# A change to a kernel

A Trainium2 kernel in Tile. Each change is traced through the code before it is run; then its result is given, and at the end why.

## The inputs

The reference program's inputs, by name, type and shape:

~~~text
x: float32 [16, 48, 48, 96]
L0_conv_in_proj_w: float32 [384, 96]
L0_conv_conv_w: float32 [3, 3, 1, 192]
L0_conv_conv_b: float32 [192]
L0_conv_x_proj_w: float32 [4, 38, 192]
L0_conv_dt_proj_w: float32 [4, 192, 6]
L0_conv_dt_proj_b: float32 [4, 192]
L0_conv_A_log: float32 [4, 192, 16]
L0_conv_Ds: float32 [4, 192]
L0_conv_out_proj_w: float32 [96, 192]
L0_conv_e1_w: float32 [384, 192]
L0_conv_e1_b: float32 [384]
L0_conv_bn1_g: float32 [384]
L0_conv_bn1_b: float32 [384]
L0_conv_bn1_m: float32 [384]
L0_conv_bn1_v: float32 [384]
L0_conv_e2_w: float32 [3, 3, 1, 384]
L0_conv_e2_b: float32 [384]
L0_conv_bn2_g: float32 [384]
L0_conv_bn2_b: float32 [384]
L0_conv_bn2_m: float32 [384]
L0_conv_bn2_v: float32 [384]
L0_conv_e3_w: float32 [96, 384]
L0_conv_e3_b: float32 [96]
L0_conv_se1_w: float32 [48, 96]
L0_conv_se1_b: float32 [48]
L0_conv_se2_w: float32 [96, 48]
L0_conv_se2_b: float32 [96]
L0_ffn_W1: float32 [384, 96]
L0_ffn_b1: float32 [384]
L0_ffn_W2: float32 [96, 384]
L0_ffn_b2: float32 [96]
L1_conv_in_proj_w: float32 [384, 96]
L1_conv_conv_w: float32 [192, 1, 3, 3]
L1_conv_conv_b: float32 [192]
L1_conv_x_proj_w: float32 [4, 38, 192]
L1_conv_dt_proj_w: float32 [4, 192, 6]
L1_conv_dt_proj_b: float32 [4, 192]
L1_conv_A_logs: float32 [768, 16]
L1_conv_Ds: float32 [768]
L1_conv_out_norm_g: float32 [192]
L1_conv_out_norm_b: float32 [192]
L1_conv_out_proj_w: float32 [96, 192]
L1_ffn_W1: float32 [384, 96]
L1_ffn_b1: float32 [384]
L1_ffn_W2: float32 [96, 384]
L1_ffn_b2: float32 [96]
~~~

## The kernel

This version passes the check below. Parts that the changes do not touch are left out, as marked.

~~~python
# ... lines 1 to 5 stand in the diff
from concourse import mybir
from concourse._compat import with_exitstack
# ... lines 8 to 14 stand in the diff
AX = mybir.AxisListType
NB = 16
HW = 48
L = HW * HW
DM = 96
DI = 192
NS = 16
DR = 6
NT = L // 128
HID = 384
PW = HW + 2
SUB = 384
CH = 2 * SUB
NCH = L // CH
ND = 32
NG = 4
GROUPS = NS // NG
STEPS = 2 * NCH * 12 * GROUPS
SHARE = (1, 0, 0, 0)
_P = np.arange(128)
KK = np.stack([np.zeros(128, int), (_P >= 64).astype(int), np.ones(128, int)])
DD = np.stack([_P, np.where(_P < 64, 128 + _P, _P), np.where(_P < 64, _P, 64 + _P)])
DB = 128 + _P % 64
class Pack:
    def __init__(self):
        self.at, self.n, self.parts = {}, 0, []
    def add(self, name, a):
        a = np.asarray(a)
        a = a.reshape(a.shape[0], -1)
        self.at[name] = (self.n, a.shape[1], a.shape[0])
        self.n += a.shape[1]
        self.parts.append(a)
    def array(self):
        out = np.zeros((128, self.n), np.float32)
        for (at, width, rows), a in zip(self.at.values(), self.parts):
            out[:rows, at : at + width] = a
        return out
def pack_scan(pk, t, in_proj_w, conv_w, conv_b, x_proj_w, dt_proj_w, dt_proj_b, a_log, ds, out_w):
# ... lines 53 to 55 left out
    pk.add(t + "wza", wt[:, DI : DI + 128])
    pk.add(t + "wzb", wt[:, DI + 128 :])
    pk.add(t + "cw", np.concatenate([conv_w[:128], conv_w[DB]], 1))
    pk.add(t + "cb", np.stack([conv_b[:128], conv_b[DB]], 1))
    wbc = np.zeros((128, 3, 4, NS, 2), np.float32)
    wdt = np.zeros((128, 3, 4, DR), np.float32)
    dtw = np.zeros((4, DR, 2, 3, 128), np.float32)
    vec = np.zeros((128, 2, 3), np.float32)
    dsv = np.zeros((128, 2, 3), np.float32)
    al = np.zeros((ND, NG, 2, 3, 4, GROUPS), np.float32)
    for pair in range(2):
        for j in range(3):
            k = 2 * pair + KK[j]
            rows = x_proj_w[k, :, DD[j]]
            for kk in range(2):
                on = KK[j] == kk
                wdt[on, j, 2 * pair + kk] = rows[on, :DR]
                wbc[on, j, 2 * pair + kk, :, 0] = rows[on, DR : DR + NS]
                wbc[on, j, 2 * pair + kk, :, 1] = rows[on, DR + NS :]
                dtw[2 * pair + kk, :, pair, j, on] = dt_proj_w[k, DD[j]][on]
            vec[:, pair, j] = dt_proj_b[k, DD[j]]
            dsv[:, pair, j] = ds[k, DD[j]]
            rates = a_log[k, DD[j]].reshape(4, ND, GROUPS, NG)
            al[:, :, pair, j] = rates.transpose(1, 3, 0, 2)
    pk.add(t + "wbc", wbc)
    pk.add(t + "wdt", wdt)
    pk.add(t + "dtw", dtw.reshape(4 * DR, -1))
    pk.add(t + "dtb", vec)
    pk.add(t + "ds", dsv)
# ... lines 85 to 89 left out
def folds():
    f = np.zeros((ND, NG, 4, 4, ND), np.float32)
    for i in range(4):
        for d in range(ND):
# ... lines 94 to 96 left out
    return ap.rearrange("p (q f) -> p q f", f=SUB)
def img(ap, w=HW):
    return ap.rearrange("p (h w) -> p h w", w=w)
def swapped(ap):
    return ap.rearrange("p (w h) -> p h w", h=HW)
NQ = L // SUB
PQ = SUB // HW
TQ = SUB // 128
class Net:
    def __init__(self, ctx, tc, wpack, at, b2, ffw):
        self.tc, self.nc = tc, tc.nc
        nc = self.nc
        pool = lambda name, **kw: ctx.enter_context(tc.tile_pool(name=name, **kw))
        self.const = pool("const", bufs=1)
        self.dram = pool("dram", bufs=1, space=bass.MemoryType.DRAM)
        self.small = pool("small", bufs=2)
# ... lines 113 to 120 stand in the diff
        self.w = self.const.tile([128, wpack.shape[1]], F32, name="wpack_sb")
        self.at = at
        half = wpack.shape[1] // 2
        nc.sync.dma_start(self.w[:, :half], wpack[:, :half])
        nc.scalar.dma_start(self.w[:, half:], wpack[:, half:])
        self.ident = self.const.tile([128, 128], F32, name="ident")
        make_identity(nc, self.ident)
        self.ones = self.const.tile([128, 128], F32, name="ones")
        nc.vector.memset(self.ones, 1.0)
        self.eps = {}
        for e in (1e-6, 1e-5):
            self.eps[e] = self.const.tile([128, 1], F32, name=f"eps{len(self.eps)}")
            nc.vector.memset(self.eps[e], e)
        self.a, self.skip = {}, {}
        for t in ("l0", "l1"):
            a = self.const.tile([128, 2 * 12 * GROUPS], F32, name=t + "_a")
            nc.scalar.activation(a, self.get(t + "al"), AF.Exp)
# ... lines 138 to 140 left out
            dv = self.get(t + "ds")
# ... lines 142 to 146 left out
        for t, bias in (("bn1", "e1b"), ("bn2", "e2b")):
            s = self.const.tile([128, 3], F32, name=t + "_s")
            nc.scalar.activation(s, self.get(t + "v"), AF.Sqrt, bias=self.eps[1e-5])
            nc.vector.reciprocal(s, s)
            nc.vector.tensor_tensor(s, s, self.get(t + "g"), ALU.mult)
            b = self.const.tile([128, 3], F32, name=t + "_b")
            nc.vector.tensor_tensor(b, self.get(bias), self.get(t + "m"), ALU.subtract)
            nc.vector.tensor_tensor(b, b, s, ALU.mult)
            nc.vector.tensor_tensor(b, b, self.get(t + "b"), ALU.add)
            self.bn[t] = (s, b)
        self.ow1 = {}
        for v, name in (("g", "ong"), ("b", "onb")):
            for i, half in enumerate("ab"):
                n = (128, 64)[i]
                o = self.const.tile([n, DM], F32, name=f"ow{half}{v}")
                nc.vector.tensor_scalar_mul(o, self.get("l1ow" + half), self.get(name)[:n, i : i + 1])
                self.ow1[v, half] = o
        self.ff = {}
        for i, t in enumerate(("l0", "l1")):
            st = self.bigt([128, HID + 3 * DM], "st")
            nc.sync.dma_start(st, ffw[:, i])
            w8 = self.const.tile([128, HID + 3 * DM], F8, name=t + "_w8")
            nc.vector.tensor_copy(w8, st, saturate=False)
            b8 = self.small.tile([128, 3], F8, name="b8")
            nc.vector.tensor_copy(b8, self.get(t + "b1"), saturate=False)
            b1 = self.const.tile([128, 3], F32, name=t + "_b1")
            nc.vector.tensor_copy(b1, b8)
            b2s = self.small.tile([128, DM], F32, name="b2s")
            nc.scalar.dma_start(b2s, b2[i : i + 1, :].broadcast_to([128, DM]))
            b28 = self.small.tile([128, DM], F8, name="b28")
            nc.vector.tensor_copy(b28, b2s, saturate=False)
            b2q = self.const.tile([128, DM], F16, name=t + "_b2")
            nc.vector.tensor_copy(b2q, b28)
            self.ff[t] = (w8, b1, b2q)
        self.taps = {}
        for name, w, at in (
# ... lines 183 to 189 left out
        ):
            dg = self.one.tile([128, 9, 128], F32, name="dg")
            for k in range(9):
                nc.vector.tensor_scalar_mul(dg[:, k, :], self.ident, self.get(w)[:, at + k : at + k + 1])
            d = self.dram.tile([128, 9 * 128], F32, name="taps_" + name)
            nc.sync.dma_start(d, dg.rearrange("p k m -> p (k m)"))
            self.taps[name] = d
        self.s = []
        for i in range(2):
            d = lambda name, shape: self.dram.tile(shape, F32, name=f"{name}_{i}")
            self.s.append(
                {
                    "x": d("x", [128, NT * DM]),
                    "xt": d("xt", [DM, L]),
                    "u": [d(f"u{j}", [128, L]) for j in range(3)],
                    "y": [d(f"y{j}", [128, L]) for j in range(3)],
                    "bc": d("bc", [4 * NS, NCH * 2 * CH]),
# ... lines 207 to 213 stand in the diff
    def bigt(self, shape, name, dt=F32):
# ... lines 215 to 252 stand in the diff
        p = self.bigt([128, PW * PW], name)
        nc.gpsimd.memset(p[:, : PW + 1], 0.0)
        sides = p[:, PW - 1 : PW - 1 + PW * (PW - 1)].rearrange("p (r w) -> p r w", w=PW)
        nc.gpsimd.memset(sides[:, :, 0:2], 0.0)
        nc.gpsimd.memset(p[:, PW * (PW - 1) :], 0.0)
# ... lines 258 to 268 stand in the diff
                nc.tensor.matmul(
                    img(o[:, :SUB]),
                    lhsT=dg[:, k, :],
                    rhs=img(p, PW)[:, PQ * q + i : PQ * q + i + PQ, j : j + HW],
# ... lines 273 to 315 stand in the diff
                    nc.scalar.activation(
                        swapped(u[2][64:])[:, PQ * q : PQ * q + PQ, :],
                        img(o[64:, :SUB]),
# ... lines 319 to 422 stand in the diff
                        lhsT=self.skip[t][:, j, :] if pair == 0 else self.ident,
                        rhs=first[:, q * SUB : (q + 1) * SUB],
# ... lines 425 to 492 stand in the diff
        s1, b1 = self.bn["bn1"]
# ... lines 494 to 547 stand in the diff
                for k, (y, w) in enumerate(terms):
                    nc.tensor.matmul(
                        o[:, i * DM : (i + 1) * DM],
                        lhsT=y[:, at : at + 128],
                        rhs=w,
# ... lines 553 to 558 stand in the diff
                nc.vector.tensor_tensor(xq, o[:, : TQ * DM], xq, ALU.add)
            else:
                for i in range(TQ):
                    at = TQ * q + i
                    nc.vector.scalar_tensor_tensor(
                        xq[:, i, :],
                        o[:, i * DM : (i + 1) * DM],
                        scale[:, at : at + 1],
                        xq[:, i, :],
# ... lines 568 to 590 stand in the diff
                nc.tensor.matmul(
                    o[:, i : i + 1],
                    lhsT=sq[:, i * 128 : (i + 1) * 128],
                    rhs=self.ones[: sq.shape[0], 0:1],
                    start=(k == 0),
# ... lines 596 to 603 stand in the diff
    def feed_forward(self, t, x):
        nc = self.nc
# ... lines 606 to 657 stand in the diff
        yield from self.before("l1", s, x)
    def final(self, i, out):
        nc, s = self.nc, self.s[i]
        ya, yb = yield from self.merge(s)
# ... lines 662 to 684 stand in the diff
    net = Net(ctx, tc, wpack, at, b2, ffw)
# ... lines 686 to 704 stand in the diff
        ("l0", i["L0_conv_conv_w"].reshape(9, DI).T, "A_log", "Ds"),
        ("l1", i["L1_conv_conv_w"].reshape(DI, 9), "A_logs", "Ds"),
    ):
        g = lambda n: i[f"L{t[1]}_conv_{n}"]
        pack_scan(
            pk,
            t,
            g("in_proj_w"),
            cw,
            g("conv_b"),
            g("x_proj_w"),
            g("dt_proj_w"),
            g("dt_proj_b"),
            g(al).reshape(4, DI, NS),
            g(ds).reshape(4, DI),
            g("out_proj_w"),
        )
        pk.add(t + "b1", cols(i[f"L{t[1]}_ffn_b1"]))
    g = lambda n: i[f"L0_conv_{n}"]
    for t in ("bn1", "bn2"):
        for v in "gbmv":
            pk.add(t + v, cols(g(f"{t}_{v}")))
    pk.add("e1b", cols(g("e1_b")))
    pk.add("e2b", cols(g("e2_b")))
    pk.add("e1a", g("e1_w").T[:128])
    pk.add("e1c", g("e1_w").T[128:])
    pk.add("e2w", g("e2_w").reshape(9, 3, 128).transpose(2, 1, 0))
    pk.add("e3w", g("e3_w").T.reshape(3, 128, DM).transpose(1, 0, 2))
# ... lines 733 to 741 left out
    for k in range(2):
        ffw[:DM, k, :HID] = i[f"L{k}_ffn_W1"].T
        ffw[:, k, HID:] = i[f"L{k}_ffn_W2"].T.reshape(3, 128, DM).transpose(1, 0, 2).reshape(128, 3 * DM)
    b2 = np.stack([i["L0_ffn_b2"], i["L1_ffn_b2"]])
    return pk, ffw, b2
def kernel(**inputs):
    import concourse.bacc as bacc
    from concourse.bass_utils import run_bass_kernel_spmd
    i = {k: np.asarray(v) for k, v in inputs.items()}
    pk, ffw, b2 = packed(i)
    x = np.ascontiguousarray(i["x"]).reshape(NB, L, DM)
    arrays = {
        "in_x_dram": x,
        "in_wpack_dram": pk.array(),
        "in_b2_dram": b2,
        "in_ffw_dram": ffw,
        "in_fold_dram": folds(),
    }
    nc = bacc.Bacc("TRN2", target_bir_lowering=False, num_devices=1)
    ap = {
        n: nc.dram_tensor(n, a.shape, mybir.dt.from_np(a.dtype), kind="ExternalInput").ap()
        for n, a in arrays.items()
    }
    out = nc.dram_tensor("out_0_dram", (NB, L, DM), F32, kind="ExternalOutput").ap()
    with tile.TileContext(nc) as tc:
        metaformer_kernel(
# ... lines 768 to 770 left out
            pk.at,
# ... lines 772 to 777 left out
    return r.results[0]["out_0_dram"].reshape(NB, HW, HW, DM)
~~~

## The check

Each version is built for the chip and then run in the instruction-level simulator with its race detector on. The run must end, and the outputs must be finite and agree with the reference within bounds. A version can fail by a data race, a semaphore race, a deadlock, NaN or inf, wrong values, a read of memory that it has not written, or a refusal by the build. The simulator fills memory that was never written with NaN and refuses most reads of bytes that still belong to an earlier tile. Tile gives a tile its slot at its first write; tiles of one tag take their slots in the order in which the code first writes them, while other ready work may be reordered; a deadlock over slots is found when the kernel is built. The race detector takes semaphore waits and drains, with what follows from them, as order. Queue order serves between TensorE's matmuls and transposes, except in the row-tile case below; on another engine it does not order a compute instruction's write after an earlier compute instruction's read, whatever the distance. It also counts as data races, when nothing orders them, two engines on one PSUM bank and 32-partition quadrant, reads included; two matmuls from different row tiles of one tiling mode into one bank and quadrant; and two Pool instructions in which different Q7 cores both read or both write the same 16 partitions, the cores being counted from each operand's start partition. A wait on an engine's compute instruction covers its earlier compute instructions. Most reads of SBUF or PSUM bytes last written under another tensor's name are refused, padding included.

## Change 1, to the kernel above

~~~diff
--- before.py
+++ after.py
@@ -1,5 +1,7 @@
+import collections
+import inspect
+import itertools
 from contextlib import ExitStack
-import ml_dtypes
 import numpy as np
 import concourse.bass as bass
 import concourse.tile as tile
@@ -8,7 +10,6 @@
 from concourse.masks import make_identity
 F32 = mybir.dt.float32
 F16 = mybir.dt.float16
-BF16 = mybir.dt.bfloat16
 F8 = mybir.dt.float8e5
 AF = mybir.ActivationFunctionType
 ALU = mybir.AluOpType
@@ -113,8 +114,7 @@
         self.sw = pool("sw", bufs=2)
         self.ps = pool("ps", bufs=2, space=bass.MemoryType.PSUM)
         self.psy = pool("psy", bufs=1, space=bass.MemoryType.PSUM)
-        self.xp = pool("xp", bufs=1)
-        self.big = pool("big", bufs=5)
+        self.big = pool("big", bufs=6)
         self.one = pool("one", bufs=1)
         self.work = pool("work", bufs=2)
         self.pq = pool("pq", bufs=2, space=bass.MemoryType.PSUM)
@@ -207,7 +207,6 @@
                     "dd": {(p, j): d(f"dd{p}{j}", [128, NCH * 2 * CH]) for p in range(2) for j in range(3)},
                 }
             )
-        self.turn = 0
     def get(self, name):
         at, width, rows = self.at[name]
         return self.w[:rows, at : at + width]
@@ -215,38 +214,81 @@
         return self.big.tile(shape, dt, name=name, tag="big")
     def pst(self, name="pst"):
         return self.pq.tile([128, 512], F32, name=name, tag="pq")
+    def piped(self, n, weight, *stages):
+        vals = [None] * n
+        for t in range(n + len(stages) - 1):
+            for k in reversed(range(len(stages))):
+                q = t - k
+                if 0 <= q < n:
+                    r = stages[k](q, vals[q])
+                    if inspect.isgenerator(r):
+                        r = yield from r
+                    vals[q] = r
+            yield weight if t < n else 1
+    def columns(self, weight, put, *terms):
+        nc = self.nc
+        def product(q, _):
+            o = self.pst()
+            for k, (w, y) in enumerate(terms):
+                nc.tensor.matmul(
+                    o[: w.shape[1], :SUB],
+                    lhsT=w,
+                    rhs=y[:, q * SUB : (q + 1) * SUB],
+                    start=(k == 0),
+                    stop=(k == len(terms) - 1),
+                )
+            return o
+        yield from self.piped(NQ, weight, product, put)
     def norm(self, x, eps):
         nc = self.nc
+        third = NT // 3
+        wide = [128, third, DM]
         m = self.small.tile([128, NT], F32, name="m")
         nc.vector.tensor_reduce(m, x, AX.X, ALU.add)
         nc.vector.tensor_scalar_mul(m, m, 1.0 / DM)
+        yield 3
         xm = self.bigt([128, NT, DM], "xm")
-        nc.gpsimd.tensor_tensor(xm, x, m.unsqueeze(2).broadcast_to([128, NT, DM]), ALU.subtract)
-        yield 6
+        for i in range(3):
+            at = slice(i * third, (i + 1) * third)
+            nc.gpsimd.tensor_tensor(
+                xm[:, at], x[:, at], m[:, at].unsqueeze(2).broadcast_to(wide), ALU.subtract
+            )
+            yield 2
+        yield 3
         sq = self.bigt([128, NT, DM], "sq")
         nc.scalar.activation(sq, xm, AF.Square)
+        yield 4
         s = self.small.tile([128, NT], F32, name="s")
         nc.vector.tensor_reduce(s, sq, AX.X, ALU.add)
-        yield 2
+        yield 3
         nc.scalar.activation(s, s, AF.Sqrt, bias=self.eps[eps], scale=1.0 / DM)
+        yield 5
         r = self.small.tile([128, NT], F32, name="r")
         nc.vector.reciprocal(r, s)
-        nc.gpsimd.tensor_tensor(xm, xm, r.unsqueeze(2).broadcast_to([128, NT, DM]), ALU.mult)
-        yield 4
+        yield 3
+        for i in range(3):
+            at = slice(i * third, (i + 1) * third)
+            nc.gpsimd.tensor_tensor(
+                xm[:, at], xm[:, at], r[:, at].unsqueeze(2).broadcast_to(wide), ALU.mult
+            )
+            yield 2
+        yield 3
         return xm
     def channels_first(self, xn, dt, name):
         nc = self.nc
         xt = self.bigt([DM, L], name, dt)
-        for q in range(NQ):
+        def turned(q, _):
             p = self.pst()
             for i in range(TQ):
                 nc.tensor.transpose(p[:DM, i * 128 : (i + 1) * 128], xn[:, TQ * q + i, :], self.ident)
+            return p
+        def put(q, p):
             out = xt[:, q * SUB : (q + 1) * SUB]
             if dt == F32:
                 nc.scalar.copy(out, p[:DM, :SUB])
             else:
                 nc.vector.tensor_copy(out, p[:DM, :SUB], saturate=False)
-            yield 1
+        yield from self.piped(NQ, 1.5, turned, put)
         return xt
     def padded(self, name):
         nc = self.nc
@@ -258,11 +300,13 @@
         return p
     def inside(self, p, q):
         return img(p, PW)[:, 1 + PQ * q : 1 + PQ + PQ * q, 1 : 1 + HW]
-    def conv(self, p, name, done):
-        nc = self.nc
+    def diagonals(self, name):
         dg = self.one.tile([128, 9, 128], F32, name="dg")
-        nc.sync.dma_start(dg.rearrange("p k m -> p (k m)"), self.taps[name])
-        for q in range(NQ):
+        self.nc.sync.dma_start(dg.rearrange("p k m -> p (k m)"), self.taps[name])
+        return dg
+    def conv(self, p, dg, put):
+        nc = self.nc
+        def nine(q, _):
             o = self.pst()
             for k in range(9):
                 i, j = divmod(k, 3)
@@ -273,43 +317,41 @@
                     start=(k == 0),
                     stop=(k == 8),
                 )
-            yield 6
-            done(q, o)
-            yield 0.8
+                if k in (1, 3, 5):
+                    yield 1.5
+            return o
+        yield from self.piped(NQ, 2, nine, put)
     def before(self, t, s, x):
         nc = self.nc
         xn = yield from self.norm(x, 1e-6)
         xt = yield from self.channels_first(xn, F32, "xt")
-        nc.scalar.dma_start(s["xt"], xt)
+        nc.sync.dma_start(s["xt"], xt)
         u = [None] * 3
         cb = self.get(t + "cb")
         for name, half in (("wxa", "a"), ("wxb", "b")):
+            dg = self.diagonals(t + half)
             p = self.padded(name)
-            for q in range(NQ):
-                o = self.pst()
-                nc.tensor.matmul(
-                    o[:, :SUB], lhsT=self.get(t + name), rhs=xt[:, q * SUB : (q + 1) * SUB], start=True, stop=True
-                )
+            def pixels(q, o):
                 nc.scalar.copy(self.inside(p, q), img(o[:, :SUB]))
-                yield 0.7
+            yield from self.columns(1.5, pixels, (self.get(t + name), xt))
             if half == "a":
                 u[0] = self.bigt([128, L], "u0")
-                def done(q, o):
+                def put(q, o):
                     nc.scalar.activation(
                         u[0][:, q * SUB : (q + 1) * SUB], o[:, :SUB], AF.Identity, bias=cb[:, 0:1]
                     )
-                yield from self.conv(p, t + half, done)
+                yield from self.conv(p, dg, put)
                 nc.scalar.activation(u[0], u[0], AF.Silu)
-                yield 1
+                yield 5
                 u[1] = self.bigt([128, L], "u1")
                 nc.scalar.copy(swapped(u[1][64:]), img(u[0][64:]))
-                yield 1
+                yield 3
                 u[2] = self.bigt([128, L], "u2")
                 nc.scalar.copy(swapped(u[2][:64]), img(u[0][:64]))
-                nc.scalar.dma_start(s["u"][0], u[0])
-                yield 1
+                nc.sync.dma_start(s["u"][0], u[0])
+                yield 3
             else:
-                def done(q, o):
+                def put(q, o):
                     nc.scalar.activation(
                         u[1][:64, q * SUB : (q + 1) * SUB], o[:64, :SUB], AF.Identity, bias=cb[:64, 1:2]
                     )
@@ -319,104 +361,116 @@
                         AF.Identity,
                         bias=cb[64:, 1:2],
                     )
-                yield from self.conv(p, t + half, done)
+                yield from self.conv(p, dg, put)
                 nc.scalar.activation(u[1][:64], u[1][:64], AF.Silu)
                 nc.scalar.activation(u[2][64:], u[2][64:], AF.Silu)
-                yield 1
+                yield 7
                 for j in (1, 2):
-                    nc.scalar.dma_start(s["u"][j], u[j])
+                    nc.sync.dma_start(s["u"][j], u[j])
         wbc = self.get(t + "wbc").rearrange("p (j m) -> p j m", j=3)
         wdt = self.get(t + "wdt").rearrange("p (j m) -> p j m", j=3)
         dts = self.bigt([4 * DR, L], "dts")
-        for c in range(NCH):
-            row = self.work.tile([128, CH], F32, name="row", tag="w3")
-            for q in range(2):
-                cs = slice(c * CH + q * SUB, c * CH + (q + 1) * SUB)
-                for w, m in ((wdt, 4 * DR), (wbc, 128)):
-                    o = self.pst()
-                    for j in range(3):
-                        nc.tensor.matmul(
-                            o[:m, :SUB], lhsT=w[:, j, :], rhs=u[j][:, cs], start=(j == 0), stop=(j == 2)
-                        )
-                    out = dts[:, cs] if m < 128 else row[:, q * SUB : (q + 1) * SUB]
-                    nc.scalar.copy(out, o[:m, :SUB])
-                    yield 2
-            to = s["bc"].rearrange("r (c w f) -> r c w f", c=NCH, w=2)[:, c]
-            nc.scalar.dma_start(to, row)
+        def put(q, o):
+            nc.scalar.copy(dts[:, q * SUB : (q + 1) * SUB], o[: 4 * DR, :SUB])
+        yield from self.columns(2, put, *((wdt[:, j, :], u[j]) for j in range(3)))
+        rows = {}
+        def put(q, o):
+            c, half = divmod(q, 2)
+            if half == 0:
+                rows[c] = self.work.tile([128, CH], F32, name="row", tag="w3")
+            nc.scalar.copy(rows[c][:, half * SUB : (half + 1) * SUB], o[:, :SUB])
+            if half == 1:
+                to = s["bc"].rearrange("r (c w f) -> r c w f", c=NCH, w=2)[:, c]
+                nc.sync.dma_start(to, rows[c])
+        yield from self.columns(2, put, *((wbc[:, j, :], u[j]) for j in range(3)))
         dtw = self.get(t + "dtw").rearrange("p (a m) -> p a m", m=128)
+        def inputs(pair, j, dl):
+            to = s["dd"][pair, j].rearrange("p (c w f) -> p c w f", c=NCH, w=2)
+            nc.sync.dma_start(to[:, :, 0, :], dl.rearrange("p (c f) -> p c f", c=NCH))
+            for c in range(NCH):
+                du = self.work.tile([128, CH], F32, name="du", tag="w3")
+                cs = slice(c * CH, (c + 1) * CH)
+                nc.gpsimd.tensor_tensor(du, dl[:, cs], u[j][:, cs], ALU.mult)
+                nc.sync.dma_start(to[:, c, 1, :], du)
+                yield 2
+        done = None
         for pair in range(2):
             for j in range(3):
                 col = 3 * pair + j
                 dl = self.bigt([128, L], "dl")
-                for q in range(NQ):
-                    o = self.pst()
-                    cs = slice(q * SUB, (q + 1) * SUB)
-                    nc.tensor.matmul(o[:, :SUB], lhsT=dtw[:, col, :], rhs=dts[:, cs], start=True, stop=True)
+                def put(q, o):
                     nc.scalar.activation(
-                        dl[:, cs], o[:, :SUB], AF.Identity, bias=self.get(t + "dtb")[:, col : col + 1]
+                        dl[:, q * SUB : (q + 1) * SUB],
+                        o[:, :SUB],
+                        AF.Identity,
+                        bias=self.get(t + "dtb")[:, col : col + 1],
                     )
-                    yield 0.7
+                yield from self.columns(1.5, put, (dtw[:, col, :], dts))
                 nc.scalar.activation(dl, dl, AF.Exp)
                 nc.scalar.activation(dl, dl, AF.Ln, bias=1.0)
-                to = s["dd"][pair, j].rearrange("p (c w f) -> p c w f", c=NCH, w=2)
-                nc.scalar.dma_start(to[:, :, 0, :], dl.rearrange("p (c f) -> p c f", c=NCH))
-                yield 1
-                for c in range(NCH):
-                    du = self.work.tile([128, CH], F32, name="du", tag="w3")
-                    cs = slice(c * CH, (c + 1) * CH)
-                    nc.gpsimd.tensor_tensor(du, dl[:, cs], u[j][:, cs], ALU.mult)
-                    nc.sync.dma_start(to[:, c, 1, :], du)
-                    yield 1.9
-    def scan(self, t, s):
-        nc = self.nc
-        rates = self.a[t].rearrange("p (a b i g) -> p a b i g", a=2, b=3, i=4)
+                yield 5
+                if done:
+                    yield from inputs(*done)
+                done = pair, j, dl
+        yield from inputs(*done)
+    def scans(self, phases):
+        nc, tc = self.nc, self.tc
         steps = []
-        for pair in range(2):
-            for c in range(NCH) if pair == 0 else reversed(range(NCH)):
-                for j in range(3):
-                    for i in range(4):
-                        for g in range(GROUPS):
-                            steps.append((pair, c, j, i, g))
-        held = {}
-        def loaded(pair, c, j, i, g):
-            if g == 0:
-                d = self.sw.tile([128, 2, CH], F32, name="d", bufs=4)
-                rows = s["dd"][pair, j][32 * i : 32 * i + 32, c * 2 * CH : (c + 1) * 2 * CH]
-                nc.sync.dma_start(
-                    d.rearrange("p w f -> p (w f)"), rows.unsqueeze(1).broadcast_to([ND, NG, 2 * CH])
-                )
-                held["d"] = d
-            kk = KK[j][32 * i]
-            if (j, i) in ((0, 0), (1, 2)):
-                b = self.sw.tile([128, 2, CH], F32, name="bc", bufs=6)
-                at = (2 * pair + kk) * NS + g * NG
-                rows = s["bc"][at : at + NG, c * 2 * CH : (c + 1) * 2 * CH]
-                nc.sync.dma_start(
-                    b.rearrange("p w f -> p (w f)"), rows.unsqueeze(0).broadcast_to([ND, NG, 2 * CH])
-                )
-                held["bc", g] = b
-            return held["d"], held["bc", g]
-        def begun(pair, c, j, i, g):
-            d, bc = loaded(pair, c, j, i, g)
+        for f, (t, s, _, _) in enumerate(phases):
+            for pair in range(2):
+                for c in range(NCH) if pair == 0 else reversed(range(NCH)):
+                    for j in range(3):
+                        for i in range(4):
+                            for g in range(GROUPS):
+                                steps.append((f, t, s, pair, c, j, i, g))
+        rates = {t: a.rearrange("p (a b i g) -> p a b i g", a=2, b=3, i=4) for t, a in self.a.items()}
+        todo = [work for _, _, work, _ in phases]
+        total = [w for _, _, _, w in phases]
+        given = [0.0] * len(phases)
+        ds, bcs, firsts, cur, pys = {}, {}, {}, {}, {}
+        folds = collections.deque()
+        kept = {"carry": None, "before": None}
+        def ready(f):
+            assert f == 0 or todo[f - 1] is None, "what a scan reads is not written yet"
+        def load_d(tile):
+            f, t, s, pair, c, j, i, g = steps[tile * GROUPS]
+            ready(f)
+            d = self.sw.tile([128, 2, CH], F32, name="d", bufs=4)
+            rows = s["dd"][pair, j][32 * i : 32 * i + 32, c * 2 * CH : (c + 1) * 2 * CH]
+            nc.sync.dma_start(d.rearrange("p w f -> p (w f)"), rows.unsqueeze(1).broadcast_to([ND, NG, 2 * CH]))
+            ds[tile] = d
+        def load_bc(block, g):
+            f, t, s, pair, c, j, i, _ = steps[block * 6 * GROUPS]
+            ready(f)
+            b = self.sw.tile([128, 2, CH], F32, name="bc", bufs=6)
+            at = (2 * pair + KK[j][32 * i]) * NS + g * NG
+            rows = s["bc"][at : at + NG, c * 2 * CH : (c + 1) * 2 * CH]
+            nc.sync.dma_start(b.rearrange("p w f -> p (w f)"), rows.unsqueeze(0).broadcast_to([ND, NG, 2 * CH]))
+            bcs[block, g] = b
+        def load_first(group):
+            f, t, s, pair, c, j, i, g = steps[group * 4 * GROUPS]
+            ready(f)
+            firsts[group] = self.sw.tile([128, CH], F32, name="first", bufs=1)
+            nc.sync.dma_start(firsts[group], s["u" if pair == 0 else "y"][j][:, c * CH : (c + 1) * CH])
+        def of(n):
+            return ds[n // GROUPS], bcs[n // (6 * GROUPS), n % GROUPS]
+        def decays(n):
+            f, t, s, pair, c, j, i, g = steps[n]
             a = self.ps.tile([128, 2, 512], F32, name="a", tag="ps").rearrange("p q f -> p (q f)")[:, :CH]
-            nc.scalar.activation(a, d[:, 0, :], AF.Exp, scale=rates[:, pair, j, i, g : g + 1])
+            nc.scalar.activation(a, of(n)[0][:, 0, :], AF.Exp, scale=rates[t][:, pair, j, i, g : g + 1])
+            cur["a", n] = a
+        def added(n):
+            d, bc = of(n)
             b = self.sw.tile([128, CH], F32, name="b", bufs=4)
             nc.gpsimd.tensor_tensor(b, d[:, 1, :], bc[:, 0, :], ALU.mult)
-            return a, b, bc[:, 1, :]
-        ready = [begun(*steps[0])]
-        before = carry = py = None
-        for n, (pair, c, j, i, g) in enumerate(steps):
-            if n + 1 < len(steps):
-                ready.append(begun(*steps[n + 1]))
-            a, b, cc = ready.pop(0)
-            cs = slice(c * CH, (c + 1) * CH)
-            if (j, i, g) == (0, 0, 0):
-                before = carry if c != (0, NCH - 1)[pair] else None
-                carry = self.sw.tile([128, 12 * GROUPS], F32, name="carry")
+            cur["b", n] = b
+        def folded(n, hc):
+            f, t, s, pair, c, j, i, g = steps[n]
+            group = n // (4 * GROUPS)
             if (i, g) == (0, 0):
                 py = self.psy.tile([128, 2, 512], F32, name="py")
-                first = self.sw.tile([128, CH], F32, name="first", bufs=1)
-                nc.sync.dma_start(first, s["u" if pair == 0 else "y"][j][:, cs])
+                pys[group] = py
+                first = firsts.pop(group)
                 for q in range(2):
                     nc.tensor.matmul(
                         py[:, q, :SUB],
@@ -425,68 +479,120 @@
                         start=True,
                         stop=False,
                     )
-            way = (lambda ap: ap) if pair == 0 else (lambda ap: ap[:, ::-1])
-            last = CH - 1 if pair == 0 else 0
-            at = (4 * j + i) * GROUPS + g
-            start = 0.0 if before is None else before[:, at : at + 1]
-            here = SHARE[self.turn % len(SHARE)] == 0
-            self.turn += 1
-            h = a if here else self.sw.tile([128, CH], F32, name="h")
-            nc.vector.tensor_tensor_scan(way(h), way(a), way(b), start, ALU.mult, ALU.add)
-            hc = self.sw.tile([128, CH], F32, name="hc", bufs=4)
-            (nc.vector if here else nc.gpsimd).tensor_tensor(hc, h, cc, ALU.mult)
-            if c != (NCH - 1, 0)[pair]:
-                nc.scalar.copy(carry[:, at : at + 1], h[:, last : last + 1])
+                if (group + 1) * 4 * GROUPS < len(steps):
+                    load_first(group + 1)
+            py = pys[group]
+            end = (i, g) == (3, GROUPS - 1)
             for q in range(2):
                 nc.tensor.matmul(
                     py[:, q, :SUB],
                     lhsT=self.fold[:, i, :],
                     rhs=hc[:, q * SUB : (q + 1) * SUB],
                     start=False,
-                    stop=((i, g) == (3, GROUPS - 1)),
+                    stop=end,
                 )
-            if (i, g) == (3, GROUPS - 1):
+            if end:
                 yt = self.sw.tile([128, CH], F32, name="yt", bufs=1)
                 nc.scalar.copy(sub(yt), py[:, :, :SUB])
-                nc.scalar.dma_start(s["y"][j][:, cs], yt)
-            yield
+                nc.sync.dma_start(s["y"][j][:, c * CH : (c + 1) * CH], yt)
+        def step(n):
+            f, t, s, pair, c, j, i, g = steps[n]
+            if (j, i, g) == (0, 0, 0):
+                kept["before"] = kept["carry"] if c != (0, NCH - 1)[pair] else None
+                kept["carry"] = self.sw.tile([128, 12 * GROUPS], F32, name="carry")
+            way = (lambda ap: ap) if pair == 0 else (lambda ap: ap[:, ::-1])
+            last = CH - 1 if pair == 0 else 0
+            at = (4 * j + i) * GROUPS + g
+            start = 0.0 if kept["before"] is None else kept["before"][:, at : at + 1]
+            a, b, cc = cur.pop(("a", n)), cur.pop(("b", n)), of(n)[1][:, 1, :]
+            here = SHARE[n % len(SHARE)] == 0
+            h = a if here else self.sw.tile([128, CH], F32, name="h")
+            nc.vector.tensor_tensor_scan(way(h), way(a), way(b), start, ALU.mult, ALU.add)
+            carried = None
+            if c != (NCH - 1, 0)[pair]:
+                carried = nc.scalar.copy(kept["carry"][:, at : at + 1], h[:, last : last + 1])
+            hc = self.sw.tile([128, CH], F32, name="hc", bufs=4)
+            def product():
+                return (nc.vector if here else nc.gpsimd).tensor_tensor(hc, h, cc, ALU.mult)
+            if here:
+                p = product()
+                if carried is not None:
+                    tc.declare_no_dep(p.ins, carried.ins, reason="both read h")
+                product = None
+            folds.append((n + (1 if here else 2), n, hc))
+            return product
+        blocks, tiles = len(steps) // (6 * GROUPS), len(steps) // GROUPS
+        bc_at = collections.defaultdict(list)
+        for block in range(blocks):
+            for g, slot in enumerate((-16, -16, -3, -2)):
+                bc_at[block * 6 * GROUPS + slot if block else -16].append((block, g))
+        load_first(0)
+        for n in range(-4 * GROUPS, len(steps) + 3):
+            for block, g in bc_at.get(n, ()):
+                load_bc(block, g)
+            if n % GROUPS == 0 and 0 <= n // GROUPS + 3 < tiles:
+                load_d(n // GROUPS + 3)
+            product = step(n) if 0 <= n < len(steps) else None
+            if 0 <= n + 2 < len(steps):
+                decays(n + 2)
+            if 0 <= n + 3 < len(steps):
+                added(n + 3)
+            if product:
+                product()
+            while folds and folds[0][0] <= n:
+                _, m, hc = folds.popleft()
+                folded(m, hc)
+            if 0 <= n < len(steps):
+                f = n // STEPS
+                share = (n % STEPS + 1) / (AHEAD * STEPS)
+                while todo[f] is not None and (given[f] < total[f] * share or share >= 1):
+                    w = next(todo[f], None)
+                    if w is None:
+                        todo[f] = None
+                    else:
+                        given[f] += w
     def merge(self, s):
         nc = self.nc
         y = []
         for j in range(3):
             y.append(self.bigt([128, L], f"y{j}"))
             nc.sync.dma_start(y[j], s["y"][j])
-        nc.gpsimd.tensor_tensor(img(y[0][:64]), img(y[0][:64]), swapped(y[2][:64]), ALU.add)
-        yield 5.5
-        nc.gpsimd.tensor_tensor(img(y[0][64:]), img(y[0][64:]), swapped(y[1][64:]), ALU.add)
-        yield 5.5
         low = self.bigt([64, L], "low")
         nc.scalar.copy(img(low), swapped(y[2][64:]))
-        yield 1
-        nc.gpsimd.tensor_tensor(y[1][:64], y[1][:64], low, ALU.add)
-        yield 5.5
+        yield 4
+        third = HW // 3
+        for into, of in ((img(y[0][:64]), swapped(y[2][:64])), (img(y[0][64:]), swapped(y[1][64:]))):
+            for i in range(3):
+                at = slice(i * third, (i + 1) * third)
+                nc.gpsimd.tensor_tensor(into[:, at], into[:, at], of[:, at], ALU.add)
+                yield 2
+        for c in range(NCH):
+            cs = slice(c * CH, (c + 1) * CH)
+            nc.gpsimd.tensor_tensor(y[1][:64, cs], y[1][:64, cs], low[:, cs], ALU.add)
+            yield 2
+        yield 3
         return y[0], y[1][:64]
     def gate(self, t, s, ya, yb):
         nc = self.nc
         xt = self.bigt([DM, L], "xt")
         nc.sync.dma_start(xt, s["xt"])
+        yield 4
         z = []
         for name, n in (("wza", 128), ("wzb", 64)):
-            z.append(self.bigt([n, L], name))
-            for q in range(NQ):
-                cs = slice(q * SUB, (q + 1) * SUB)
-                o = self.pst()
-                nc.tensor.matmul(o[:n, :SUB], lhsT=self.get(t + name), rhs=xt[:, cs], start=True, stop=True)
-                nc.scalar.copy(z[-1][:, cs], o[:n, :SUB])
-                yield 0.7
+            zi = self.bigt([n, L], name)
+            z.append(zi)
+            def put(q, o):
+                nc.scalar.copy(zi[:, q * SUB : (q + 1) * SUB], o[:n, :SUB])
+            yield from self.columns(1.5, put, (self.get(t + name), xt))
         for zi in z:
             nc.scalar.activation(zi, zi, AF.Silu)
-        yield 1
+        yield 8
         for zi, y in zip(z, (ya, yb)):
             for c in range(NCH):
                 cs = slice(c * CH, (c + 1) * CH)
                 nc.gpsimd.tensor_tensor(y[:, cs], y[:, cs], zi[:, cs], ALU.mult)
-                yield 1.9
+                yield 2
+        yield 3
         return z
     def branch(self, ya, yb):
         nc = self.nc
@@ -494,54 +600,54 @@
         s2, b2 = self.bn["bn2"]
         t2 = self.bigt([DM, L], "t2")
         for m in range(3):
+            dg = self.diagonals(f"e{m}")
             p = self.padded("e1")
-            for q in range(NQ):
-                cs = slice(q * SUB, (q + 1) * SUB)
-                o = self.pst()
-                for i, (name, y) in enumerate((("e1a", ya), ("e1c", yb))):
-                    nc.tensor.matmul(
-                        o[:, :SUB],
-                        lhsT=self.get(name)[:, m * 128 : (m + 1) * 128],
-                        rhs=y[:, cs],
-                        start=(i == 0),
-                        stop=(i == 1),
-                    )
+            def pixels(q, o):
                 nc.scalar.activation(
                     self.inside(p, q), img(o[:, :SUB]), AF.Relu, bias=b1[:, m : m + 1], scale=s1[:, m : m + 1]
                 )
-                yield 1.4
-            def done(q, o):
+            ms = slice(m * 128, (m + 1) * 128)
+            yield from self.columns(2, pixels, (self.get("e1a")[:, ms], ya), (self.get("e1c")[:, ms], yb))
+            full = self.bigt([128, L], "tm")
+            def put(q, o):
+                nc.scalar.activation(
+                    full[:, q * SUB : (q + 1) * SUB],
+                    o[:, :SUB],
+                    AF.Relu,
+                    bias=b2[:, m : m + 1],
+                    scale=s2[:, m : m + 1],
+                )
+            yield from self.conv(p, dg, put)
+            def put(q, o):
                 cs = slice(q * SUB, (q + 1) * SUB)
-                tm = self.work.tile([128, SUB], F32, name="tm", tag="w1")
-                nc.scalar.activation(tm, o[:, :SUB], AF.Relu, bias=b2[:, m : m + 1], scale=s2[:, m : m + 1])
-                o = self.pst()
-                nc.tensor.matmul(
-                    o[:DM, :SUB], lhsT=self.get("e3w")[:, m * DM : (m + 1) * DM], rhs=tm, start=True, stop=True
-                )
                 if m == 0:
                     nc.scalar.activation(t2[:, cs], o[:DM, :SUB], AF.Identity, bias=self.get("e3b"))
                 else:
                     nc.vector.tensor_tensor(t2[:, cs], o[:DM, :SUB], t2[:, cs], ALU.add)
-            yield from self.conv(p, f"e{m}", done)
+            yield from self.columns(1.5, put, (self.get("e3w")[:, m * DM : (m + 1) * DM], full))
         mean = self.small.tile([DM, 1], F32, name="mean")
         nc.vector.tensor_reduce(mean, t2, AX.X, ALU.add)
         nc.vector.tensor_scalar_mul(mean, mean, 1.0 / L)
+        yield 4
         o = self.pst()
         nc.tensor.matmul(o[:48, :1], lhsT=self.get("se1w"), rhs=mean, start=True, stop=True)
+        yield 3
         s48 = self.small.tile([48, 1], F32, name="s48")
         nc.scalar.activation(s48, o[:48, :1], AF.Relu, bias=self.get("se1b"))
-        yield 2.4
+        yield 3
         o = self.pst()
         nc.tensor.matmul(o[:DM, :1], lhsT=self.get("se2w"), rhs=s48, start=True, stop=True)
+        yield 3
         s96 = self.small.tile([DM, 1], F32, name="s96")
         nc.scalar.activation(s96, o[:DM, :1], AF.Sigmoid, bias=self.get("se2b"))
+        yield 4
         dg = self.small.tile([DM, DM], F32, name="dg96")
         nc.vector.tensor_scalar_mul(dg, self.ident[:DM, :DM], s96)
-        yield 1
+        yield 3
         return t2, dg
     def add_out(self, x, terms, scale=None):
         nc = self.nc
-        for q in range(NQ):
+        def product(q, _):
             o = self.pst()
             for i in range(TQ):
                 at = (TQ * q + i) * 128
@@ -553,6 +659,10 @@
                         start=(k == 0),
                         stop=(k == len(terms) - 1),
                     )
+                if i < TQ - 1:
+                    yield len(terms) / 2
+            return o
+        def put(q, o):
             xq = x[:, TQ * q : TQ * (q + 1), :]
             if scale is None:
                 xq = xq.rearrange("p s c -> p (s c)")
@@ -568,23 +678,32 @@
                         ALU.mult,
                         ALU.add,
                     )
-            yield TQ * len(terms) / 2
+        yield from self.piped(NQ, len(terms) / 2, product, put)
     def centred(self, ya, yb):
         nc = self.nc
         both = (ya, yb)
         squares = [self.bigt([y.shape[0], L], "sq") for y in both]
-        for q in range(NQ):
+        def put(q, o):
             cs = slice(q * SUB, (q + 1) * SUB)
+            for y in both:
+                n = y.shape[0]
+                nc.vector.scalar_tensor_tensor(y[:, cs], o[:n, :SUB], -1.0 / DI, y[:, cs], ALU.mult, ALU.add)
+            return cs
+        def square(q, cs):
+            for y, sq in zip(both, squares):
+                nc.scalar.activation(sq[:, cs], y[:, cs], AF.Square)
+        def total(q, _):
             o = self.pst()
             for i, y in enumerate(both):
                 nc.tensor.matmul(
-                    o[:, :SUB], lhsT=self.ones[: y.shape[0], :], rhs=y[:, cs], start=(i == 0), stop=(i == 1)
+                    o[:, :SUB],
+                    lhsT=self.ones[: y.shape[0], :],
+                    rhs=y[:, q * SUB : (q + 1) * SUB],
+                    start=(i == 0),
+                    stop=(i == 1),
                 )
-            for y, sq in zip(both, squares):
-                n = y.shape[0]
-                nc.vector.scalar_tensor_tensor(y[:, cs], o[:n, :SUB], -1.0 / DI, y[:, cs], ALU.mult, ALU.add)
-                nc.scalar.activation(sq[:, cs], y[:, cs], AF.Square)
-            yield 2.4
+            return o
+        yield from self.piped(NQ, 2.5, total, put, square)
         o = self.pst()
         for i in range(NT):
             for k, sq in enumerate(squares):
@@ -596,8 +715,10 @@
                     stop=(k == 1),
                 )
             yield 0.8
+        yield 2
         r = self.small.tile([128, NT], F32, name="rt")
         nc.scalar.activation(r, o[:, :NT], AF.Sqrt, bias=self.eps[1e-5], scale=1.0 / DI)
+        yield 5
         nc.vector.reciprocal(r, r)
         yield 1
         return r
@@ -606,52 +727,69 @@
         w8, b1, b2 = self.ff[t]
         xn = yield from self.norm(x, 1e-5)
         xq = yield from self.channels_first(xn, F8, "xq")
-        for q in range(NQ):
-            h1 = self.work.tile([128, 3, SUB], F16, name="h1", tag="w3")
-            for m in range(3):
-                o = self.pst()
-                nc.tensor.matmul(
-                    o[:, :SUB],
-                    lhsT=w8[:DM, m * 128 : (m + 1) * 128],
-                    rhs=xq[:, q * SUB : (q + 1) * SUB],
-                    start=True,
-                    stop=True,
-                )
-                nc.scalar.copy(h1[:, m, :], o[:, :SUB])
-                yield 0.7
-                nc.vector.tensor_scalar(h1[:, m, :], h1[:, m, :], b1[:, m : m + 1], 0.0, ALU.add, ALU.max)
-            hq = self.work.tile([128, 3, SUB], F8, name="hq", tag="w1")
-            nc.vector.tensor_copy(hq, h1, saturate=False)
-            yield 0.7
+        hq = self.bigt([128, 3, L], "hq", F8)
+        h1 = {}
+        def hidden(n, _):
+            q, m = divmod(n, 3)
+            o = self.pst()
+            nc.tensor.matmul(
+                o[:, :SUB],
+                lhsT=w8[:DM, m * 128 : (m + 1) * 128],
+                rhs=xq[:, q * SUB : (q + 1) * SUB],
+                start=True,
+                stop=True,
+            )
+            return o
+        def rounded(n, o):
+            q, m = divmod(n, 3)
+            if m == 0:
+                h1[q] = self.work.tile([128, 3, SUB], F16, name="h1", tag="w3")
+            nc.scalar.copy(h1[q][:, m, :], o[:, :SUB])
+        def relu(n, _):
+            q, m = divmod(n, 3)
+            h = h1[q][:, m, :]
+            nc.vector.tensor_scalar(h, h, b1[:, m : m + 1], 0.0, ALU.add, ALU.max)
+            if m == 2:
+                nc.vector.tensor_copy(hq[:, :, q * SUB : (q + 1) * SUB], h1[q], saturate=False)
+        yield from self.piped(3 * NQ, 1.5, hidden, rounded, relu)
+        def product(q, _):
             o = self.pst()
             for i in range(TQ):
+                at = (TQ * q + i) * 128
                 for m in range(3):
                     nc.tensor.matmul(
                         o[:, i * DM : (i + 1) * DM],
-                        lhsT=hq[:, m, i * 128 : (i + 1) * 128],
+                        lhsT=hq[:, m, at : at + 128],
                         rhs=w8[:, HID + m * DM : HID + (m + 1) * DM],
                         start=(m == 0),
                         stop=(m == 2),
                     )
+            return o
+        def half(q, o):
             y1 = self.work.tile([128, TQ, DM], F16, name="y1")
             nc.scalar.copy(y1.rearrange("p s c -> p (s c)"), o[:, : TQ * DM])
-            yield 0.5
+            return y1
+        def add(q, y1):
             nc.gpsimd.tensor_tensor(y1, y1, b2.unsqueeze(1).broadcast_to([128, TQ, DM]), ALU.add)
             xs = x[:, TQ * q : TQ * (q + 1), :]
             nc.gpsimd.tensor_tensor(xs, xs, y1, ALU.add)
-            yield 1.5
+        yield from self.piped(NQ, 2, product, half, add)
+        yield 2
     def tokens(self, src):
-        x = self.xp.tile([128, NT, DM], F32, name="xs")
+        x = self.bigt([128, NT, DM], "xs")
         self.nc.sync.dma_start(x, src)
         return x
     def first(self, i, src):
-        yield from self.before("l0", self.s[i], self.tokens(src))
+        x = self.tokens(src)
+        yield 4
+        yield from self.before("l0", self.s[i], x)
     def middle(self, i, src):
         nc, s = self.nc, self.s[i]
         ya, yb = yield from self.merge(s)
         yield from self.gate("l0", s, ya, yb)
         t2, dg = yield from self.branch(ya, yb)
         x = self.tokens(src)
+        yield 4
         yield from self.add_out(x, [(ya, self.get("l0owa")), (yb, self.get("l0owb")), (t2, dg)])
         yield from self.feed_forward("l0", x)
         nc.sync.dma_start(s["x"], x.rearrange("p s c -> p (s c)"))
@@ -662,23 +800,13 @@
         r = yield from self.centred(ya, yb)
         za, zb = yield from self.gate("l1", s, ya, yb)
         x = self.tokens(s["x"].rearrange("p (s c) -> p s c", c=DM))
+        yield 4
         yield from self.add_out(x, [(ya, self.ow1["g", "a"]), (yb, self.ow1["g", "b"])], r)
         yield from self.add_out(x, [(za, self.ow1["b", "a"]), (zb, self.ow1["b", "b"])])
         yield from self.feed_forward("l1", x)
         nc.sync.dma_start(out, x)
-WORK = {"first": 201, "middle": 464, "final": 151}
-AHEAD = 0.94
-def together(scan, others):
-    total = sum(WORK[name] for name, _ in others)
-    def all_others():
-        for _, gen in others:
-            yield from gen
-    other, done = all_others(), 0
-    for n, _ in enumerate(scan):
-        while done < total * (n + 1) / (AHEAD * STEPS):
-            done += next(other, 1e9)
-    for _ in other:
-        pass
+WORK = {"first": 320, "middle": 720, "final": 244}
+AHEAD = 268 / 288
 @with_exitstack
 def metaformer_kernel(ctx: ExitStack, tc: tile.TileContext, x, wpack, at, b2, ffw, fold, out):
     nc = tc.nc
@@ -686,19 +814,24 @@
     net.fold = net.const.tile([128, 4, 128], F32, name="fold_sb")
     nc.scalar.dma_start(net.fold.rearrange("p a b -> p (a b)"), fold)
     image = lambda ap, m: ap[m].rearrange("(s p) c -> p s c", p=128)
-    first = lambda m: ("first", net.first(m % 2, image(x, m)))
-    middle = lambda m: ("middle", net.middle(m % 2, image(x, m)))
-    final = lambda m: ("final", net.final(m % 2, image(out, m)))
-    scan = lambda t, m: net.scan(t, net.s[m % 2])
-    for _ in first(0)[1]:
-        pass
+    first = lambda m: (net.first(m % 2, image(x, m)), WORK["first"])
+    middle = lambda m: (net.middle(m % 2, image(x, m)), WORK["middle"])
+    final = lambda m: (net.final(m % 2, image(out, m)), WORK["final"])
+    phases = []
+    def phase(t, m, *work):
+        gens = [g for g, _ in work]
+        phases.append((t, net.s[m % 2], itertools.chain(*gens), sum(w for _, w in work)))
     for m in range(0, NB, 2):
-        together(scan("l0", m), [final(m - 1), first(m + 1)] if m else [first(m + 1)])
-        together(scan("l0", m + 1), [middle(m)])
-        together(scan("l1", m), [middle(m + 1)])
-        together(scan("l1", m + 1), [final(m), first(m + 2)] if m + 2 < NB else [final(m)])
-    for _ in final(NB - 1)[1]:
-        pass
+        phase("l0", m, *([final(m - 1)] if m else []), first(m + 1))
+        phase("l0", m + 1, middle(m))
+        phase("l1", m, middle(m + 1))
+        phase("l1", m + 1, final(m), *([first(m + 2)] if m + 2 < NB else []))
+    with tc.manual_schedule():
+        for _ in first(0)[0]:
+            pass
+        net.scans(phases)
+        for _ in final(NB - 1)[0]:
+            pass
 def packed(i):
     pk = Pack()
     for t, cw, al, ds in (
~~~

### Trace

1. Hunks in order.
- Imports; `BF16` removed.
- Pool `xp` removed, tag `big` 5 to 6 slots; `tokens` moves `xs` into `big`.
- `piped` and `columns` stagger producer and consumer on tag `pq` (2 banks).
- `norm`, `channels_first` and `conv` are cut into pieces; `diagonals` loads `dg` (pool `one`, 1 slot) earlier.
- `before`: DMAs move to `nc.sync`; `inputs` for one `dl` runs after the next `dl` is built.
- `scan` becomes `scans`: prefetch of `d` (4), `bc` (6), `first` (1), `a` (`ps`, 2), `b` (4); folds deferred; `tc.declare_no_dep`.
- `merge`, `gate`, `add_out`, `centred` repipelined; `branch` gains the `big` tile `full`; `feed_forward` gains the `big` tile `hq`.
- All issue runs under `tc.manual_schedule()`, which the Trainium skill does not describe; written order is taken as queue order.

2. `piped`. Each tick runs stages in `reversed` order: t=0 product(0); t=1 put(0), product(1); t=6 put(5) alone. product(q) takes the bank of q-2, whose put was written at tick q-1. Closures `put` are consumed by `yield from` before the loop variable moves. In `add_out` the `start=(k == 0)` groups in one bank each finish before the next opens, so cleared bits hit only finished columns.

3. Can six `big` slots run out?
- `before` in `middle`: `ya`, `yb`, `t2` die at `add_out`, `x` at `norm`. The `dl` loop holds u0, u1, u2, `dts` and two `dl`: 6. The third `dl` is first written after `inputs` of the first has been issued, so its slot is due.
- `branch`: `ya`, `yb`, `t2`, `p`, `full`: 5; the next `p` is the sixth, and the earlier `p` is dead by then.
- `gate`: `ya`, `yb`, `xt`, two `z`: 5.
- `final`: `ya`, `yb`, `za`, `zb`, `x`: 5. `feed_forward`: `x`, `xm`, `sq`, `xq`, `hq`, at most 5.
None exceeds 6. `hq` is 3×2304 = 6912 B, under the `PW * PW * 4` = 10000 B slot.

4. Space. `big` adds 10016 B, `xp` frees 18×96×4 = 6912 B, and tag `w1` (2×1536 B) loses both users, freeing 3072 B: net +32 B. The total cannot be formed. PSUM: `ps` 2×2, `psy` 2, `pq` 2 = 8 banks, unchanged.

5. Scan slots, by tick n.
- `a`: `decays(n + 2)` follows `step(n)`. For a `here` step the product on `h = a` and the carry copy are issued inside `step(n)`; otherwise only the scan reads `a`. a(n) has all readers issued before a(n+2) asks.
- `b`: `added(n + 3)` after scan(n) leaves b(n+1..n+3) live: fits 4.
- `d`: tile T+3 loads at n=4T; tile T-1 was last read by `decays(4T-1)` at tick 4T-3.
- `bc`: block B (24 steps) loads g0, g1 at 24B-16, making 6 live. g2 loads at 24B-3; the old g0 is last read at step 24B-4, whose Pool `product()` is issued that tick. g3 at 24B-2 follows old g1 at step 24B-3. Block 0 loads all four at -16, before `added(0)` at -3.
- `hc`: written at tick n, folded at n+1 or n+2, so at most 3 of 4.
- Fold order: entries due 2 (step 0), 2 (step 1), 4, 5, 6, 6; the deque pops in step order, and the last, step len-1, is due at len+1, inside the range.

6. DRAM order between phases. `AHEAD * STEPS` = 268, so `share >= 1` near n%288 = 267 drains `todo[f]`. The first `load_bc` of the next phase comes at n%288 = 272, `load_d` at 276, `load_first` at 274. `ready` holds even if rounding delays the drain a tick.
`y` within a phase: pair 1 starts at c=2 with group 9. `load_first(9)` reads y[0] chunk 2, stored at the end of group 6. `load_first(11)` is issued at the start of group 10 and reads y[2] chunk 2, stored at the end of group 8. Both stores precede their loads.
Across phases: the last folds of phase f fall at ticks 0 and 1 of phase f+1, and the work of f+1 starts at tick 0. `middle(m)` in phase `("l0", m + 1)` opens with `merge`, loading `s["y"][j]` of image m, which the previous phase scans.

7. Step 6 needs the ticks counted. Step 287 has 287%4 = 3, so `here` is true and it is due at tick 288. Step 286 (286%4 = 2) is `here` too, due 287. At tick n=288 the `while folds` loop runs `folded(287)`, with `end` true and the store to `s["y"][2]`, before the work block of that tick calls `next(todo[f])`. The store is therefore written ahead of the `merge` load, and Tile orders them. This closes only by that one-tick margin.

8. The declared independence. In `step`, for `here` steps:
`h = a if here else self.sw.tile(...)`
`carried = nc.scalar.copy(kept["carry"][:, at : at + 1], h[:, last : last + 1])`
`p = product()`, which is `nc.vector.tensor_tensor(hc, h, cc, ALU.mult)`
`tc.declare_no_dep(p.ins, carried.ins, reason="both read h")`.
`a` comes from `self.ps`, so `h` is PSUM, 768 columns over two banks and all 128 partitions. `SHARE = (1, 0, 0, 0)` makes `here` true for n%4 = 1, 2, 3. At n=1: pair 0, c=0, `c != NCH - 1`, so `carried` exists; `last` = 767 lies in the second bank (columns 512 to 1023). ScalarE reads column 767 on four quadrants; VectorE reads columns 0 to 767 on the same quadrants.

9. What orders these two reads? Both wait for the scan of step 1. The edge between them, which Tile draws for two engines on one bank, is the one the declaration removes. Is there a path around it? The product also waits on `cc` (a DMA) and an `hc` slot, fresh at n=1. The scan of step 1 waited on `decays(1)`, issued at tick -1, ahead of the copy on ScalarE. `decays(3)` waits on both readers but comes after them. The copy is written first, so it holds no wait on the product. The Trainium skill, "PSUM — Partial Sum Buffer", states that a ScalarE read against a VectorE read on one bank and quadrant raises the collision error and returns wrong data; the check counts it as a data race, reads included. For pair 1, `last` = 0 gives the same conflict in the first bank. The declaration would be harmless only where `h` is SBUF, and there `here` is false and it is not made.

10. Remaining operands. These VectorE instructions take one PSUM tensor input each: the scan `a`, the product `h`, `add_out` `o`. Pool sees only SBUF (`h` from `sw` when not `here`). The split Pool instructions in `merge` keep their partition ranges and write separate thirds. `hq[:, m, at : at + 128]` is fully written by `relu` at m=2 for each q before `product`. `rows[c]` has both halves written before its DMA.

11. Weighing. Slots, space and DRAM order close, step 7 narrowly. A build refusal from the +32 B or from a slot cycle under `manual_schedule` is possible but not shown by any count. The unordered ScalarE and VectorE reads of `a` stand on every schedule, from step n=1 of the first scan, provided `declare_no_dep` does what its name and arguments say. The forecast is a PSUM bank conflict reported as a data race.

Verdict before the run: it fails with a data race (chance of passing: 10 in 100).

### Result

The version failed with a data race.

~~~text
PsumBankConflict: PSUM bank conflict (core 0): Activation READ(a_809) and the earlier DVE READ(a_809) both use PSUM bank 3, partitions 0-31, and nothing orders them: the earlier instruction is DVE instruction #107 and engine Activation is only synchronized with DVE instructions through #106.
Prior Instruction I-830 : DVE TensorTensor wait:S[DVE_49]>=106 out=[dt.float32@hc_829_set:[[768, 128], [1, 768]]] in=[dt.float32@a_809_set:[[1024, 128], [1, 768]], dt.float32@bc_791_set+768:[[1536, 128], [1, 768]]] op=AluOpType.mult  update:S[DVE_49]++1
Current Instruction I-828 : ACT TensorCopy wait:S[DVE_49]>=106 out=[dt.float32@carry_815_set+1:[[48, 128], [1, 1]]] in=[dt.float32@a_809_set+767:[[1024, 128], [1, 1]]]  update:S[Activation_49]++1
~~~

## Trying a fix

Steps 8 and 9 found this: `I-828` is the carry copy reading `a_809+767`, `I-830` the product reading all 768 columns. Both wait for `DVE_49` at 106, the scan, and neither for the other. The repair restores the removed edge, so `tc.declare_no_dep` goes; no other printed line declares one.

~~~diff
--- before.py
+++ after.py
@@ -516,7 +516,5 @@
                 return (nc.vector if here else nc.gpsimd).tensor_tensor(hc, h, cc, ALU.mult)
             if here:
-                p = product()
-                if carried is not None:
-                    tc.declare_no_dep(p.ins, carried.ins, reason="both read h")
+                product()
                 product = None
             folds.append((n + (1 if here else 2), n, hc))
~~~

Without the declaration Tile makes the VectorE product wait for the ScalarE copy written before it, on every step with `h = a`. The copy waits only for the scan and earlier work, so the new edge points backward in written order and closes no cycle. No tile or slot is added. The main risk is a second fault, in the deferred folds or the DRAM reuse between phases, that the early stop hid; the counts of steps 3, 5, 6 and 7 speak against it. Chance of passing: 85 in 100.

The patched version passed the check.

The run confirms that the product and the copy are now ordered; it was not run on a chip. The patch is a cure. It restores an order that reads by two engines on one bank and quadrant need. The forecast's "on every step with `h = a`" is false: where `c` is `(NCH - 1, 0)[pair]`, no copy exists. Writing the copy after `product()`, as before the change, would make the copy wait instead.

## Why change 1 failed

The deciding rule comes from the check and the Trainium skill, "PSUM — Partial Sum Buffer": two engines on one bank and quadrant conflict, reads included. The original kernel had the same two reads with no declaration, so Tile ordered them, the copy after the product.

A chip could be harmed, if the two reads meet in one bank: that skill page reports a collision error and wrong data for overlapping ScalarE and VectorE reads.

The trace in hindsight. The forecast before the first run was right. Steps 8 and 9 decided it, naming n=1 and column 767, both matched by the message. Five remarks are false, none of them deciding the verdict. Step 1 says that all issue runs under `tc.manual_schedule()`; the constructor `Net(...)` and the DMA into `net.fold` issue their instructions before that block opens. Step 5 lists the folds as due at 2, 2, 4, 5, 6, 6; steps 2 and 3 are `here` steps, so the list is 2, 2, 3, 4, 6, 6. Step 5 also has the last step due at len+1; it is a `here` step and is due at len. Step 6 puts the last folds of a phase at ticks 0 and 1 of the next; only `folded(287)` falls there, at tick 0. The fifth is in step 7, "This closes only by that one-tick margin"; the margin is zero ticks, since `folded(287)` and the first work of the next phase both fall at tick 288, ordered by statement order. Step 1's reading of `tc.manual_schedule()` was an assumption; step 4 could not form its total. The version built, so the space and slot-cycle doubts are settled, and the message confirms what `declare_no_dep` does. The patched version keeps the written order of steps 5 to 7 and passed, so no second fault was hidden from the check.

To carry over. When a change declares two readers independent, check whether the shared tile, through any alias such as `h = a`, lies in PSUM. Reads by two engines on one bank and quadrant still need an order.
